# A change to a kernel

A Trainium2 kernel in Tile. Each change is traced through the code before it is run; then its result is given, and at the end why.

## The inputs

The reference program's inputs, by name, type and shape:

~~~text
x: float32 [4, 512, 64, 64]
L0_conv_w_qkv: float32 [192, 512]
L0_conv_w_out: float32 [512, 64]
L0_conv_scale: float32 [1]
L1_conv_router_w: float32 [8, 512]
L1_conv_router_b: float32 [8]
L1_conv_w1: float32 [8, 128, 512, 1, 1]
L1_conv_w2: float32 [8, 128, 128, 3, 3]
L1_conv_w3: float32 [8, 512, 128, 1, 1]
L1_conv_g1: float32 [128]
L1_conv_b1: float32 [128]
L1_conv_m1: float32 [128]
L1_conv_v1: float32 [128]
L1_conv_g2: float32 [128]
L1_conv_b2: float32 [128]
L1_conv_m2: float32 [128]
L1_conv_v2: float32 [128]
L1_conv_g3: float32 [512]
L1_conv_b3: float32 [512]
L1_conv_m3: float32 [512]
L1_conv_v3: float32 [512]
L2_conv_Wq: float32 [64, 512]
L2_conv_bq: float32 [64]
L2_conv_Wk: float32 [64, 512]
L2_conv_bk: float32 [64]
L2_conv_Wv: float32 [512, 512]
L2_conv_bv: float32 [512]
L2_conv_gamma: float32 [1]
L3_conv_w_proj: float32 [1024, 512]
L3_conv_b_proj: float32 [1024]
L3_conv_discount: float32 [512]
L3_conv_gamma: float32 [1]
~~~

## The kernel

This version passes the check below. Parts that the changes do not touch are left out, as marked.

~~~python
from contextlib import ExitStack
import concourse.bass as bass
import concourse.tile as tile
from concourse import mybir
from concourse.masks import make_identity
from concourse._compat import with_exitstack
F32 = mybir.dt.float32
AF = mybir.ActivationFunctionType
ALU = mybir.AluOpType
AX = mybir.AxisListType
PSUM = bass.MemoryType.PSUM
B, C, H, W = 4, 512, 64, 64
P = 128
HW = H * W
NB = 512
NBLK = HW // NB
ROWS = NB // W
KC = C // P
D = 64
NT = HW // P
TPB = NB // P
NPAIR = NBLK // 2
E = 8
NPIECE = KC + 9 + KC
PW = W + 2
BIG = (H + 2) * PW
G1, B1, M1, V1, G2, B2, M2, V2 = range(8)
G3, B3, M3, V3 = 8, 12, 16, 20
BQK, BPROJ, DISC, RB, SCALE, GAM2, GAM3 = 24, 25, 33, 37, 45, 46, 47
# ... lines 30 to 35 stand in the diff
                experts, wqk_t, wv_t, bv, wproj_t, prm, out):
    nc = tc.nc
    const = ctx.enter_context(tc.tile_pool(name="const", bufs=1))
    wlate = ctx.enter_context(tc.tile_pool(name="wlate", bufs=1))
    xpool = ctx.enter_context(tc.tile_pool(name="xpool", bufs=5))
    bigp = ctx.enter_context(tc.tile_pool(name="bigp", bufs=3))
    fourp = ctx.enter_context(tc.tile_pool(name="fourp", bufs=6))
    blkp = ctx.enter_context(tc.tile_pool(name="blkp", bufs=7))
    small = ctx.enter_context(tc.tile_pool(name="small", bufs=2))
    ps = ctx.enter_context(tc.tile_pool(name="ps", bufs=2, space=PSUM))
    def pair_psum(name):
        return ps.tile([P, 2, NB], F32, tag="s", name=name, bufs=3)
    def bank(name, shape=(P, NB)):
        return ps.tile(list(shape), F32, tag="acc", name=name)
    def four(name):
        return fourp.tile([P, 2, NB], F32, tag="four", name=name)
    def block(name, shape=(P, NB)):
        return blkp.tile(list(shape), F32, tag="blk", name=name)
    def flat(t):
        return t.rearrange("p h n -> p (h n)")
    def late_weights(src, shape, name):
# ... lines 57 to 72 stand in the diff
        return prm_sb[:, i:i + n]
    wout_sb = const.tile([P, C], F32, tag="wout", name="wout_sb")
    for h in range(2):
        nc.sync.dma_start(wout_sb[h * D:(h + 1) * D, :], wout_t)
    router_sb = const.tile([P, KC, E], F32, tag="router", name="router_sb")
    nc.sync.dma_start(router_sb, router_t.rearrange("(kc p) e -> p kc e", p=P))
    wqk_sb = const.tile([P, KC, 2 * D], F32, tag="wqk", name="wqk_sb")
    nc.sync.dma_start(wqk_sb, wqk_t.rearrange("(kc p) o -> p kc o", p=P))
    wv_sb = const.tile([P, KC, C], F32, tag="wv", name="wv_sb")
    nc.sync.dma_start(wv_sb, wv_t.rearrange("(kc p) o -> p kc o", p=P))
    bv_sb = const.tile([P, C], F32, tag="bv", name="bv_sb")
    nc.sync.dma_start(bv_sb, bv.to_broadcast([P, C]))
    nc.gpsimd.tensor_scalar(wv_sb, wv_sb, col(GAM2), None, ALU.mult)
    nc.gpsimd.tensor_scalar(bv_sb, bv_sb, col(GAM2), None, ALU.mult)
    ident = const.tile([P, P], F32, tag="ident", name="ident")
    make_identity(nc, ident)
    ones = const.tile([P, P], F32, tag="ones", name="ones")
    nc.gpsimd.memset(ones, 1.0)
# ... lines 91 to 99 left out
    for j, n, _, _, _, v in groups:
        nc.vector.tensor_scalar(bn_v[:, j:j + n], col(v, n), 1e-5, None, ALU.add)
    nc.scalar.activation(bn_s, bn_v, AF.Sqrt)
    nc.vector.reciprocal(bn_v, bn_s)
    for j, n, g, be, m, _ in groups:
        nc.vector.tensor_tensor(bn_s[:, j:j + n], bn_v[:, j:j + n], col(g, n), ALU.mult)
        nc.vector.tensor_tensor(bn_v[:, j:j + n], bn_s[:, j:j + n], col(m, n), ALU.mult)
        nc.vector.tensor_tensor(bn_t[:, j:j + n], col(be, n), bn_v[:, j:j + n], ALU.subtract)
    stat = const.tile([P, 2, B * NPAIR], F32, tag="stat", name="stat")
    wr_sb = const.tile([P, E], F32, tag="wr", name="wr_sb")
    def router_of_values():
        wo_t = pair_psum("wo_t")
        wot_sb = block("wot_sb")
        for kc in range(KC):
            nc.tensor.transpose(wo_t[:, 0, kc * P:(kc + 1) * P], wout_sb[:, kc * P:(kc + 1) * P], ident)
        nc.vector.tensor_copy(wot_sb, wo_t[:, 0, :])
        for kc in range(KC):
            nc.tensor.matmul(wo_t[:, 1, 0:E], wot_sb[:, kc * P:(kc + 1) * P], router_sb[:, kc, :],
                             start=kc == 0, stop=kc == KC - 1)
        nc.vector.tensor_scalar(wr_sb, wo_t[:, 1, 0:E], col(SCALE), 1.0 / HW, ALU.mult, ALU.mult)
    def layer0(b, xs):
        tc.keep_in_program_order(nc.scalar.preload_act_table_set("natural_log_exp_and_others"))
        ex0 = late_weights(experts[0:KC].rearrange("n p e c -> p n e c"), [P, KC, E, P], f"ex_{b}_0")
        key = bigp.tile([P, HW], F32, tag="big", name=f"key_{b}")
        qv = bigp.tile([P, 2, NPAIR * NB], F32, tag="big", name=f"qv_{b}")
        qry = qv[:, 0, :]
        vt = qv[:, 1, :].rearrange("p (t d) -> p t d", d=D)
        ring4 = bigp.tile([P, 4, 2, NB], F32, tag="big", name=f"ring_{b}")
        ringx = xpool.tile([P, 4, 2, NB], F32, tag="x", name=f"ringx_{b}")
        ring = [ring4[:, i] for i in range(4)] + [ringx[:, i] for i in range(4)]
        ring += [four(f"ring_{b}_{i}") for i in range(8, RING)]
        pool_acc = small.tile([P, KC, NPAIR], F32, tag="pool_acc", name=f"pool_{b}")
# ... lines 132 to 136 left out
        def v_transpose(pr, vv, vsb):
            tr = vv[:, 1, :].rearrange("p (j c) -> p j c", c=P)
            for j in range(TPB):
                nc.tensor.transpose(tr[:, j, :], vsb[:, j * P:(j + 1) * P], ident)
            t0 = pr * 2 * TPB
            nc.vector.tensor_copy(
                vt[:, t0:t0 + 2 * TPB, :].rearrange("p (h j) d -> p j h d", h=2),
                tr.rearrange("p j (h d) -> p j h d", h=2))
        pend = None
        for pr in range(NPAIR):
            kq = pair_psum(f"kq_{b}_{pr}")
            project_in(kq[:, 0, :], 0, pr)
            project_in(kq[:, 1, :], D, pr)
            for h in range(2):
                n0 = (2 * pr + h) * NB
                for to in range(2):
                    nc.scalar.copy(key[to * D:(to + 1) * D, n0:n0 + NB], kq[h * D:(h + 1) * D, 0, :])
            nc.vector.tensor_copy(qry[:, pr * NB:(pr + 1) * NB], kq[:, 1, :])
            vv = pair_psum(f"vv_{b}_{pr}")
            project_in(vv[:, 0, :], 2 * D, pr)
            vsb = block(f"vsb_{b}_{pr}")
# ... lines 158 to 162 left out
        def scores(i):
            pr, kt = divmod(i, NT)
            s = pair_psum(f"s_{b}_{i}")
            for h in range(2):
                r = slice(h * D, (h + 1) * D)
# ... lines 168 to 171 left out
            if kt == 1:
                accs[pr] = four(f"acc_{b}_{pr}")
                nc.vector.tensor_tensor(accs[pr], ring[(i - 1) % RING], p, ALU.add)
            elif kt > 1:
                nc.vector.tensor_tensor(accs[pr], accs[pr], p, ALU.add)
        def values(i):
            pr, kt = divmod(i, NT)
            if kt == 0:
                avs[pr] = bank(f"av_{b}_{pr}")
# ... lines 181 to 185 left out
            if pr < NPAIR - 1:
                av = block(f"avsb_{b}_{pr}")
                nc.scalar.copy(av, avs[pr])
# ... lines 189 to 191 left out
        def sums(pr, early=True):
            av, acc = avs[pr], accs[pr]
            den = bank(f"den_{b}_{pr}")
            for h in range(2):
                nc.tensor.matmul(den[h * D:(h + 1) * D, :], ones[:, 0:D], acc[:, h, :],
                                 start=True, stop=True)
            rec = block(f"rec_{b}_{pr}")
            nc.vector.reciprocal(rec, den)
            o = block(f"o_{b}_{pr}")
            if pr >= NPAIR - 2:
                i = pr - NPAIR + 2
# ... lines 203 to 208 left out
        def sum_range(pr):
            i = b * NPAIR + pr
            nc.vector.tensor_reduce(stat[:, 0, i:i + 1], recs[pr], AX.X, ALU.add)
            nc.vector.tensor_reduce(stat[:, 1, i:i + 1], recs[pr], AX.X, ALU.min)
        def out_product(pr, m):
            y = pair_psum(f"y_{b}_{pr}_{m}")
            for h in range(2):
                r = slice(h * D, (h + 1) * D)
# ... lines 217 to 219 left out
        def add_out(pr, m, y):
            nc.vector.scalar_tensor_tensor(xs[pr][:, m, :], flat(y), col(SCALE), xs[pr][:, m, :],
                                           ALU.mult, ALU.add,
                                           accum_out=pool_acc[:, m, pr:pr + 1] if pr < NPAIR - 2 else None)
# ... lines 224 to 226 left out
        junk = four(f"junk_{b}")
        for pr in range(NPAIR - 2, NPAIR):
            for kc in range(KC):
                nc.scalar.activation(flat(junk), xs[pr][:, kc, :], AF.Copy, accum_out=pool_acc[:, kc, pr:pr + 1])
        groups = [range(i, min(i + RING // 2, NPAIR * NT)) for i in range(0, NPAIR * NT, RING // 2)]
        late = []
        for g, group in enumerate(groups):
# ... lines 234 to 240 left out
            for _ in range(2):
                if late and late[0][0] < g:
                    late.pop(0)[1]()
            for i in groups[g - 1]:
                pr = values(i)
                if pr is not None:
                    late.append((g, lambda pr=pr: sums(pr)))
                    if pr < NPAIR - 2:
                        late += [(g + 1, lambda pr=pr, m=m: out_step(pr, m)) for m in range(KC)]
        assert not [t for t in late if t[0] < len(groups) - 1], late
        pooled = small.tile([P, KC], F32, tag="pooled", name=f"pooled_{b}")
        nc.vector.tensor_reduce(pooled, pool_acc, AX.X, ALU.add)
        nc.vector.tensor_scalar(pooled, pooled, 1.0 / HW, None, ALU.mult)
        base = small.tile([P, E], F32, tag="base", name=f"base_{b}")
        nc.vector.tensor_scalar(base, router_sb[:, 0, :], pooled[:, 0:1], None, ALU.mult)
        for kc in range(1, KC):
# ... lines 257 to 259 left out
        pr = NPAIR - 1
        for i in groups[-1]:
            values(i)
        with tc.manual_schedule(engines={mybir.EngineType.DVE}):
            sums(pr, early=False)
            for m in range(KC):
                y = out_product(pr - 1, m)
                nc.scalar.activation(ring[8 + m], y, AF.Copy, scale=col(SCALE))
# ... lines 268 to 270 left out
            logit = bank(f"logit_{b}", (P, E))
            nc.tensor.matmul(logit, ones, prod, start=True, stop=True)
            rw = small.tile([P, E], F32, tag="rw", name=f"rw_{b}")
            nc.vector.tensor_tensor(rw, logit, col(RB, E), ALU.add)
            nc.scalar.activation(rw, rw, AF.Exp, scale=-1.0)
            nc.vector.tensor_scalar(rw, rw, 1.0, None, ALU.add)
            nc.vector.reciprocal(rw, rw)
            diag = four(f"diag_{b}").rearrange("p h (e c) -> p (h e) c", c=P)
            for e in range(E):
                nc.vector.tensor_scalar(diag[:, e, :], ident, rw[:, e:e + 1], None, ALU.mult)
            ys.append(out_product(pr, 2))
            add_out(pr, 0, ys[0])
            mix = bank(f"mix_{b}", (P, KC, P))
            for e in range(E):
                nc.tensor.matmul(mix, diag[:, e, :], ex0[:, :, e, :], start=e == 0, stop=e == E - 1)
            ys.append(out_product(pr, 3))
            for m in range(1, KC):
                add_out(pr, m, ys[m])
            for m in range(KC):
                xm = xs[pr - 1][:, m, :]
                nc.vector.tensor_tensor(xm, xm, flat(ring[8 + m]), ALU.add)
# ... lines 292 to 300 stand in the diff
            nc.sync.dma_start(ex[:, 0:n], experts[j:j + n].rearrange("n p e c -> p n e c"))
            acc = wc[:, j:j + n, :]
            nc.vector.tensor_scalar(acc, ex[:, 0:n, 0, :], rw[:, 0:1], None, ALU.mult)
            for e in range(1, E):
                nc.vector.scalar_tensor_tensor(acc, ex[:, 0:n, e, :], rw[:, e:e + 1], acc,
                                               ALU.mult, ALU.add)
        mix_experts(4, 3, bigp, "big")
        mix_experts(7, 3, xpool, "x")
        mix_experts(10, 3, bigp, "big")
        wl = wlate.tile([P, 2 * HW // 2], F32, tag="late", name=f"wl_{b}")
        v05 = wl[:, 0:HW // 2].rearrange("p (k n) -> p k n", k=2)
        taps = wl[:, HW // 2:HW // 2 + 15 * P].rearrange("p (k d c) -> p k d c", k=5, d=3)
        g0, g1, g2 = (wc[:, KC:KC + 9, :].rearrange("p (d x) c -> p x d c", x=3)[:, i] for i in range(3))
        u5 = g2
        part = block(f"part_{b}", (P, 4, P))[:, 0:3, :]
        nc.scalar.activation(taps[:, 0], g0, AF.Copy, scale=0.25)
        for k, c0, c1 in ((1, -1 / 6, 1 / 6), (3, 1 / 24, -1 / 12)):
            c2 = -1 / 6 if k == 1 else 1 / 6
            nc.scalar.activation(part, g0, AF.Copy, scale=c0)
# ... lines 320 to 322 left out
        h1 = bigp.tile([P, H + 2, PW], F32, tag="big", name=f"h1_{b}")
        for edge in (0, PW - 1):
            nc.gpsimd.memset(h1[:, 1:H + 1, edge:edge + 1], 0.0)
        v14 = xpool.tile([P, 4, HW // 4], F32, tag="x", name=f"v14_{b}")
        for pr in range(NPAIR):
            y = pair_psum(f"c1_{b}_{pr}")
# ... lines 329 to 332 left out
            rows = h1[:, 1 + 2 * pr * ROWS:1 + 2 * (pr + 1) * ROWS, :]
            nc.scalar.activation(rows[:, :, 1:1 + W], y.rearrange("p h (r w) -> p (h r) w", w=W), AF.Relu,
                                 bias=bn_t[:, 0:1], scale=bn_s[:, 0:1])
            d = [rows[:, :, j:j + W - 3:4] for j in range(6)]
            n0, n1 = pr * NB // 2, (pr + 1) * NB // 2
            def plane(v):
                return v.rearrange("p (r t) -> p r t", t=W // 4)
            def add(to, u, c, v):
                nc.vector.scalar_tensor_tensor(to, u, c, v, ALU.mult, ALU.add)
            t4 = block(f"t4_{b}_{pr}", (P, 2, NB // 2))
            t2 = block(f"t2_{b}_{pr}", (P, 2, NB // 2))
            tb, ta, te, td = (plane(t[:, i]) for t in (t4, t2) for i in range(2))
# ... lines 345 to 349 left out
            nc.vector.tensor_tensor(v2, ta, tb, ALU.subtract)
            nc.vector.tensor_tensor(te, d[3], d[1], ALU.subtract)
            nc.vector.tensor_tensor(td, d[4], d[2], ALU.subtract)
# ... lines 353 to 356 left out
            nc.vector.tensor_tensor(ta, d[5], d[3], ALU.subtract)
            add(v5, te, -4.0, ta)
            if pr == 1:
                mix_experts(13, 4, bigp, "big")
        def conv2(pr):
            ym = pair_psum(f"c2_{b}_{pr}").rearrange("p h (k n) -> p (h k) n", k=2)
            ye = bank(f"c2e_{b}_{pr}", (P, 2, NB // 2))
            c0, n = pr * NB // 2, W // 4
            for k, y in ((1, ym[:, 0]), (2, ym[:, 2]), (3, ym[:, 1]), (4, ym[:, 3]), (0, ye[:, 0]), (5, ye[:, 1])):
                v = v05[:, k // 5, :] if k % 5 == 0 else v14[:, k - 1, :]
                for dy in (1, 0, 2):
                    a, z = c0 + (dy - 1) * n, c0 + (dy - 1) * n + NB // 2
                    lo, hi = max(a, 0), min(z, HW // 4)
                    u = u5[:, dy, :] if k == 5 else taps[:, k, dy, :]
                    nc.tensor.matmul(y[:, lo - a:hi - a], u, v[:, lo:hi], start=dy == 1, stop=dy == 2)
            sp, dq = (block(f"{n}_{b}_{pr}", (P, 2, NB // 2)) for n in ("sp", "dq"))
            nc.scalar.copy(sp, ym[:, 2:4])
            nc.vector.tensor_tensor(dq, ym[:, 0:2], sp, ALU.subtract)
            nc.vector.tensor_tensor(sp, ym[:, 0:2], sp, ALU.add)
            yy = four(f"yy_{b}_{pr}").rearrange("p h (k n) -> p (h k) n", k=2)
# ... lines 377 to 381 left out
            h2 = four(f"h2_{b}_{pr}")
            nc.scalar.activation(flat(h2).rearrange("p (n j) -> p n j", j=4), yy.rearrange("p j n -> p n j"),
                                 AF.Relu, bias=bn_t[:, 1:2], scale=bn_s[:, 1:2])
            return h2
        def conv3(pr, h2):
            for m in range(KC):
                y = pair_psum(f"c3_{b}_{pr}_{m}")
                for h in range(2):
                    nc.tensor.matmul(y[:, h, :], wc[:, KC + 9 + m, :], h2[:, h, :], start=True, stop=True)
# ... lines 391 to 398 stand in the diff
        kts = {}
        def features(w, pair):
            z = pair_psum(f"z_{b}_{w}_{pair[0]}")
            for i, pr in enumerate(pair):
                for kc in range(KC):
                    for h in range(2):
                        nc.tensor.matmul(z[h * D:(h + 1) * D, i, :], wqk_sb[:, kc, w * D:(w + 1) * D],
                                         xs[pr][:, kc, h * NB:(h + 1) * NB], start=kc == 0, stop=kc == KC - 1)
            return lambda: softplus(w, pair, z)
        def softplus(w, pair, z):
            i = 2 * (len(kts) // 2 % 2)
            e, u = sp[:, i], sp[:, i + 1]
            pos, ln = four(f"pos_{b}_{w}_{pair[0]}"), four(f"ln_{b}_{w}_{pair[0]}")
            nc.scalar.activation(e, z, AF.Abs, bias=col(BQ2 + w))
            nc.scalar.activation(pos, z, AF.Relu, bias=col(BQ2 + w))
            nc.scalar.activation(e, e, AF.Exp, scale=-1.0)
            nc.vector.tensor_scalar(u, e, 1.0, None, ALU.add)
            nc.scalar.activation(ln, u, AF.Ln)
            nc.vector.scalar_tensor_tensor(u, u, -1.0, e, ALU.add, ALU.subtract)
            nc.vector.tensor_tensor(pos, pos, ln, ALU.add)
            for i, pr in enumerate(pair):
                if w:
                    k = block(f"k_{b}_{pr}")
                    nc.vector.scalar_tensor_tensor(k, pos[:, i, :], 1.0, u[:, i, :], ALU.mult, ALU.subtract,
                                                   accum_out=ks[:, pr:pr + 1])
                    kts[w, pr] = k
                else:
                    nc.vector.tensor_tensor(qs[:, pr, :], pos[:, i, :], u[:, i, :], ALU.subtract)
                    kts[w, pr] = None
        def key_transpose(pair):
            ktr = pair_psum(f"ktr_{b}_{pair[0]}")
            for i, pr in enumerate(pair):
                for j in range(TPB):
                    nc.tensor.transpose(ktr[:, i, j * P:(j + 1) * P], kts[1, pr][:, j * P:(j + 1) * P], ident)
            kt = four(f"kt_{b}_{pair[0]}")
            nc.vector.tensor_copy(kt, ktr)
            for i, pr in enumerate(pair):
                kts[pr] = kt[:, i, :].rearrange("p (j c) -> p j c", c=P)
        moved = []
        def move(pr, j):
            xtr = pair_psum(f"xtr_{b}_{pr}_{j}")
# ... lines 440 to 443 left out
            xt = four(f"xt_{b}_{pr}_{j}")
            (nc.scalar.copy if j % 2 or (pr > 1 and j) else nc.vector.tensor_copy)(xt, xtr)
            moved.append(xt)
        def products(pr, between=()):
            between = list(between)
            for j in range(TPB):
                t = pr * TPB + j
                if j + 2 < TPB:
                    move(pr, j + 2)
                elif between:
                    between.pop(0)()
                xt = moved.pop(0)
                for h in range(2):
                    nc.tensor.matmul(g[h * D:(h + 1) * D, :], kts[pr][:, j, h * D:(h + 1) * D], xt[:, h, :],
                                     start=t == 0, stop=t == NPAIR * TPB - 1)
        def ahead(pr):
            return [lambda j=j: move(pr, j) for j in range(2)]
        h2 = {0: conv2(0), 1: conv2(1)}
        conv3(0, h2[0])
# ... lines 463 to 469 stand in the diff
        with tc.manual_schedule(engines={mybir.EngineType.DVE}):
            key_transpose((0, 1))
            rest()
        for step in ahead(0):
            step()
        conv3(3, h2[3])
        products(0, ahead(1))
        features(1, (2, 3))()
        products(1, ahead(2))
        rest = features(0, (2, 3))
        def normed(pr):
            den = bank(f"den2_{b}_{pr}")
            nc.tensor.matmul(den, kbd, qs[:, pr, :], start=True, stop=True)
            nrm = block(f"nrm_{b}_{pr}")
            nc.vector.reciprocal(nrm, den)
            nc.vector.tensor_tensor(qs[:, pr, :], qs[:, pr, :], nrm, ALU.mult)
        with tc.manual_schedule(engines={mybir.EngineType.DVE}):
            kfold = bank(f"kfold_{b}", (P, NPAIR))
# ... lines 488 to 490 left out
            for h in range(2):
                r = slice(h * D, (h + 1) * D)
                nc.vector.tensor_scalar(kbd[r, r], ones[r, 0:D], ksum[r, :], 1e-6, ALU.mult, ALU.add)
            key_transpose((2, 3))
            rest()
        normed(0)
        products(2, ahead(3))
        normed(1)
        products(3, [lambda: normed(2)])
        g_sb = block(f"gsb_{b}", (P, C))
        nc.scalar.copy(g_sb, g)
        gk = pair_psum(f"gk_{b}")
        for kc in range(KC):
            nc.tensor.matmul(gk[:, 0, kc * P:(kc + 1) * P], g_sb[:, kc * P:(kc + 1) * P], fold,
                             start=True, stop=True)
        gt = block(f"gt_{b}", (P, KC, P))
        nc.scalar.copy(gt, gk[:, 0, :].rearrange("p (kc c) -> p kc c", c=P))
        normed(3)
        kvp = gk[:, 1, :]
        for kc in range(KC):
            nc.tensor.matmul(kvp, gt[:, kc, :], wv_sb[:, kc, :], start=kc == 0, stop=kc == KC - 1)
        kv = small.tile([P, C], F32, tag="kv", name=f"kv_{b}", bufs=1)
        nc.vector.scalar_tensor_tensor(kv, bv_sb, ksum, kvp, ALU.mult, ALU.add)
        def add_values(pr, ms=range(KC)):
            for m in ms:
                y = pair_psum(f"wv_{b}_{pr}_{m}")
                for h in range(2):
                    r = slice(h * D, (h + 1) * D)
                    nc.tensor.matmul(y[:, h, :], kv[r, m * P:(m + 1) * P], qs[r, pr, :],
# ... lines 520 to 581 stand in the diff
    fit = small.tile([P, 2], F32, tag="fit", name="fit", bufs=1)
    nc.vector.tensor_scalar(fit[:, 0:1], ends[:, 0:1], 1.0 / SUM_LO, None, ALU.is_le)
    nc.vector.tensor_scalar(fit[:, 1:2], ends[:, 1:2], 1.0 / SUM_HI, None, ALU.is_ge)
    nc.vector.tensor_tensor(fit[:, 0:1], fit[:, 0:1], fit[:, 1:2], ALU.mult)
    cnt = bank("cnt", (1, 2))
    nc.tensor.matmul(cnt, fit[:, 0:1], ones[:, 0:2], start=True, stop=True)
    nc.vector.tensor_copy(fits, cnt)
@with_exitstack
def general(ctx: ExitStack, tc: tile.TileContext, x, wqkv_t, wout_t, router_t,
                experts, wqk_t, wv_t, bv, wproj_t, prm, out):
    nc = tc.nc
    const = ctx.enter_context(tc.tile_pool(name="g_const", bufs=1))
    xpool = ctx.enter_context(tc.tile_pool(name="g_xpool", bufs=5))
    bigp = ctx.enter_context(tc.tile_pool(name="g_bigp", bufs=3))
    expp = ctx.enter_context(tc.tile_pool(name="g_expp", bufs=2))
    blkp = ctx.enter_context(tc.tile_pool(name="g_blkp", bufs=2))
# ... lines 598 to 603 left out
    def load_x(b):
        tiles = []
        for kc in range(KC):
            t = xpool.tile([P, HW], F32, tag="x", name=f"x_{b}_{kc}")
            nc.sync.dma_start(t, x[b, kc * P:(kc + 1) * P, :])
            tiles.append(t)
        return tiles
    wqkv_sb = const.tile([P, KC, 3 * D], F32, tag="wqkv", name="wqkv_sb")
    nc.scalar.dma_start(wqkv_sb, wqkv_t.rearrange("(kc p) o -> p kc o", p=P))
    xs = load_x(0)
    prm_sb = const.tile([P, NPRM], F32, tag="prm", name="prm_sb")
    nc.scalar.dma_start(prm_sb, prm)
    wout_sb = const.tile([D, C], F32, tag="wout", name="wout_sb")
# ... lines 617 to 621 left out
    wv_sb = const.tile([P, KC, C], F32, tag="wv", name="wv_sb")
    nc.scalar.dma_start(wv_sb, wv_t.rearrange("(kc p) o -> p kc o", p=P))
    bv_sb = const.tile([D, C], F32, tag="bv", name="bv_sb")
    nc.scalar.dma_start(bv_sb, bv.to_broadcast([D, C]))
    wproj_sb = const.tile([P, KC, 2 * C], F32, tag="wproj", name="wproj_sb")
    nc.scalar.dma_start(wproj_sb, wproj_t.rearrange("(kc p) o -> p kc o", p=P))
    def col(i, n=1):
        return prm_sb[:, i:i + n]
    ident = const.tile([P, P], F32, tag="ident", name="ident")
    make_identity(nc, ident)
    ones = const.tile([P, P], F32, tag="ones", name="ones")
    nc.gpsimd.memset(ones, 1.0)
# ... lines 634 to 637 left out
    for j, n, _, _, _, v in groups:
        nc.vector.tensor_scalar(bn_v[:, j:j + n], col(v, n), 1e-5, None, ALU.add)
    nc.scalar.activation(bn_s, bn_v, AF.Sqrt)
    nc.vector.reciprocal(bn_v, bn_s)
    for j, n, g, be, m, _ in groups:
        nc.vector.tensor_tensor(bn_s[:, j:j + n], bn_v[:, j:j + n], col(g, n), ALU.mult)
        nc.vector.tensor_tensor(bn_v[:, j:j + n], bn_s[:, j:j + n], col(m, n), ALU.mult)
        nc.vector.tensor_tensor(bn_t[:, j:j + n], col(be, n), bn_v[:, j:j + n], ALU.subtract)
    inner = const.tile([P, ROWS, W], F32, tag="inner", name="inner")
    nc.gpsimd.memset(inner, 1.0)
    nc.gpsimd.memset(inner[:, :, 0:1], 0.0)
    def layer0(b, xs):
        key = bigp.tile([D + 1, HW], F32, tag="big", name=f"key_{b}")
        qry = bigp.tile([D + 1, HW], F32, tag="big", name=f"qry_{b}")
        vt = bigp.tile([P, NT, P], F32, tag="big", name=f"vt_{b}")
# ... lines 653 to 655 left out
        def v_transpose(nb, vsb):
            tr = ps.tile([P, TPB, D], F32, tag="tr", name=f"vtr_{b}_{nb}")
            for j in range(TPB):
                nc.tensor.transpose(tr[:, j, :], vsb[:, j * P:(j + 1) * P], ident[:D, :D])
            nc.vector.tensor_copy(vt[:, nb * TPB:(nb + 1) * TPB, 0:D], tr)
        pend = None
        for nb in range(NBLK):
            blk = slice(nb * NB, (nb + 1) * NB)
# ... lines 664 to 669 left out
            nc.scalar.copy(key[0:D, blk], kq[0:D, :])
            nc.vector.tensor_copy(qry[0:D, blk], kq[D:P, :])
            vsb = blkp.tile([D, NB], F32, tag="t0", name=f"vsb_{b}_{nb}")
            nc.scalar.copy(vsb, vp)
# ... lines 674 to 683 left out
        def max_end(qb, mx):
            neg = small.tile([P, TPB], F32, tag="neg", name=f"neg_{b}_{qb}")
            nc.vector.tensor_reduce(neg, mx, AX.X, ALU.max, negate=True)
            tr = ps.tile([1, NB], F32, tag="tr", name=f"mtr_{b}_{qb}")
            for j in range(TPB):
                nc.tensor.transpose(tr[:, j * P:(j + 1) * P], neg[:, j:j + 1], ident)
            nc.vector.tensor_copy(qry[D:D + 1, qb * NB:(qb + 1) * NB], tr)
        def project(qb, av):
            blk = slice(qb * NB, (qb + 1) * NB)
            rec = blkp.tile([D, NB], F32, tag="t1", name=f"rec_{b}_{qb}")
# ... lines 694 to 696 left out
            def finish():
                for m in range(KC):
                    y = ps.tile([P, NB], F32, tag="tr", name=f"y_{b}_{qb}_{m}")
                    nc.tensor.matmul(y, wout_sb[:, m * P:(m + 1) * P], o, start=True, stop=True)
                    nc.vector.scalar_tensor_tensor(
                        xs[m][:, blk], y, col(SCALE), xs[m][:, blk], ALU.mult, ALU.add,
                        accum_out=pool_acc[:, m, qb:qb + 1])
            return finish
        def new_mx(qb):
            return small.tile([P, TPB, NBLK], F32, tag="mx", name=f"mx_{b}_{qb}")
# ... lines 707 to 711 left out
        for qb in range(NBLK):
            blk = slice(qb * NB, (qb + 1) * NB)
# ... lines 714 to 738 left out
    def layer1(b, xs, pool_acc):
        pooled = small.tile([P, KC], F32, tag="pooled", name=f"pooled_{b}")
        nc.vector.tensor_reduce(pooled, pool_acc, AX.X, ALU.add)
        nc.vector.tensor_scalar(pooled, pooled, 1.0 / HW, None, ALU.mult)
        prod = small.tile([P, KC, E], F32, tag="prod", name=f"prod_{b}")
        logit = ps.tile([P, E], F32, tag="tr", name=f"logit_{b}")
        for kc in range(KC):
            nc.vector.tensor_scalar(prod[:, kc, :], router_sb[:, kc, :], pooled[:, kc:kc + 1], None, ALU.mult)
            nc.tensor.matmul(logit, ones, prod[:, kc, :], start=kc == 0, stop=kc == KC - 1)
        rw = small.tile([P, E], F32, tag="rw", name=f"rw_{b}")
        nc.vector.tensor_tensor(rw, logit, col(RB, E), ALU.add)
        nc.scalar.activation(rw, rw, AF.Sigmoid)
        wc = bigp.tile([P, NPIECE, P], F32, tag="big", name=f"wc_{b}")
        for j in range(NPIECE):
# ... lines 753 to 758 left out
        h1 = bigp.tile([P, H + 2, PW], F32, tag="big", name=f"h1_{b}")
        nc.gpsimd.memset(h1[:, 0, :], 0.0)
        nc.gpsimd.memset(h1[:, H + 1, :], 0.0)
        nc.gpsimd.memset(h1[:, 1:H + 1, 0:1], 0.0)
        nc.gpsimd.memset(h1[:, 1:H + 1, PW - 1:PW], 0.0)
        h2 = bigp.tile([P, HW], F32, tag="big", name=f"h2_{b}")
        for nb in range(NBLK):
            blk = slice(nb * NB, (nb + 1) * NB)
# ... lines 767 to 769 left out
            nc.scalar.activation(h1[:, 1 + nb * ROWS:1 + (nb + 1) * ROWS, 1:1 + W],
                                 y.rearrange("p (r w) -> p r w", w=W), AF.Relu,
                                 bias=bn_t[:, 0:1], scale=bn_s[:, 0:1])
        for nb in range(NBLK):
            y = mm_psum(f"c2_{b}_{nb}")
            for t in range(9):
                dy, dx = divmod(t, 3)
                nc.tensor.matmul(y.rearrange("p (r w) -> p r w", w=W), wc[:, KC + t, :],
                                 h1[:, nb * ROWS + dy:(nb + 1) * ROWS + dy, dx:dx + W],
                                 start=t == 0, stop=t == 8)
            nc.scalar.activation(h2[:, nb * NB:(nb + 1) * NB], y, AF.Relu,
                                 bias=bn_t[:, 1:2], scale=bn_s[:, 1:2])
        for nb in range(NBLK):
            blk = slice(nb * NB, (nb + 1) * NB)
            for m in range(KC):
# ... lines 785 to 788 left out
                nc.scalar.activation(xs[m][:, blk], xs[m][:, blk], AF.Relu, bias=bn_t[:, 2 + m:3 + m])
    def layer2(b, xs):
        qk = bigp.tile([P, HW], F32, tag="big", name=f"qk_{b}")
        ks8 = small.tile([P, NBLK], F32, tag="ks8", name=f"ks8_{b}")
        g = ps.tile([D, C], F32, tag="acc", name=f"g_{b}")
        def features(nb):
            blk = slice(nb * NB, (nb + 1) * NB)
# ... lines 796 to 799 left out
            nc.vector.tensor_scalar(pos, z, col(BQK), 0.0, ALU.add, ALU.max)
            e = blkp.tile([P, NB], F32, tag="p", name=f"e_{b}_{nb}", bufs=3)
            nc.scalar.activation(e, z, AF.Abs, bias=col(BQK))
            nc.scalar.activation(e, e, AF.Exp, scale=-1.0)
            u = blkp.tile([P, NB], F32, tag="t1", name=f"u_{b}_{nb}")
            nc.vector.tensor_scalar(u, e, 1.0, None, ALU.add)
            d = blkp.tile([P, NB], F32, tag="t2", name=f"d_{b}_{nb}")
            nc.vector.tensor_scalar(d, u, -1.0, 2.0 ** -23, ALU.add, ALU.max)
            nc.vector.reciprocal(d, d)
            ln = blkp.tile([P, NB], F32, tag="t3", name=f"ln_{b}_{nb}")
# ... lines 810 to 815 left out
        def products(nb):
            ktr = ps.tile([P, TPB, D], F32, tag="tr", name=f"ktr_{b}_{nb}")
            for j in range(TPB):
                n0 = nb * NB + j * P
                nc.tensor.transpose(ktr[:, j, :], qk[D:P, n0:n0 + P], ident[D:P, D:P])
            kt = blkp.tile([P, TPB, D], F32, tag="kt", name=f"kt_{b}_{nb}")
            nc.scalar.copy(kt, ktr)
            def move(j):
# ... lines 824 to 827 left out
                xt = blkp.tile([P, C], F32, tag="xt", name=f"xt_{b}_{nb}_{j}")
                (nc.scalar.copy if j % 2 else nc.vector.tensor_copy)(xt, xtr)
                return xt
            xt = move(0)
            for j in range(TPB):
                nxt = move(j + 1) if j + 1 < TPB else None
                t = nb * TPB + j
                nc.tensor.matmul(g, kt[:, j, :], xt, start=t == 0, stop=t == NT - 1)
                xt = nxt
# ... lines 837 to 846 left out
        nc.vector.tensor_scalar(kbc, ones[0:D, :], ksum, 1e-6, ALU.mult, ALU.add)
        g_sb = blkp.tile([D, C], F32, tag="t0", name=f"gsb_{b}")
        nc.scalar.copy(g_sb, g)
        gtr = ps.tile([P, KC, D], F32, tag="tr", name=f"gtr_{b}")
        for kc in range(KC):
# ... lines 852 to 854 left out
        kvp = ps.tile([D, C], F32, tag="acc", name=f"kvp_{b}")
        for kc in range(KC):
            nc.tensor.matmul(kvp, gt[:, kc, :], wv_sb[:, kc, :], start=kc == 0, stop=kc == KC - 1)
        kv = blkp.tile([D, C], F32, tag="kv", name=f"kv_{b}", bufs=1)
        nc.vector.scalar_tensor_tensor(kv, bv_sb, ksum, kvp, ALU.mult, ALU.add)
        nc.vector.tensor_scalar(kv, kv, prm_sb[0:D, GAM2:GAM2 + 1], None, ALU.mult)
        for nb in range(NBLK):
            blk = slice(nb * NB, (nb + 1) * NB)
            den = ps.tile([P, NB], F32, tag="tr", name=f"den_{b}_{nb}")
            nc.tensor.matmul(den, kbc, qk[0:D, blk], start=True, stop=True)
            nrm = blkp.tile([P, NB], F32, tag="t1", name=f"nrm_{b}_{nb}")
            nc.vector.reciprocal(nrm, den)
            for m in range(KC):
                y = mm_psum(f"wv_{b}_{nb}_{m}")
                nc.tensor.matmul(y, kv[:, m * P:(m + 1) * P], qk[0:D, blk], start=True, stop=True)
                t = blkp.tile([P, NB], F32, tag="t2", name=f"wvt_{b}_{nb}_{m}")
                nc.vector.tensor_tensor(t, y, nrm, ALU.mult)
                nc.gpsimd.tensor_tensor(xs[m][:, blk], xs[m][:, blk], t, ALU.add)
    def layer3(b, xs):
        def scanned(m):
            t = bigp.tile([P, W, H], F32, tag="big", name=f"cols_{b}_{m}")
            tf = t.rearrange("p w h -> p (w h)")
            tv = t.rearrange("p w h -> p h w")
            s = bigp.tile([P, H, W], F32, tag="big", name=f"rows_{b}_{m}")
            sf = s.rearrange("p h w -> p (h w)")
            for nb in range(NBLK):
                blk = slice(nb * NB, (nb + 1) * NB)
                y = mm_psum(f"ps_{b}_{m}_{nb}")
                for kc in range(KC):
                    nc.tensor.matmul(y, wproj_sb[:, kc, C + m * P:C + (m + 1) * P], xs[kc][:, blk],
                                     start=kc == 0, stop=kc == KC - 1)
                nc.scalar.activation(tv[:, nb * ROWS:(nb + 1) * ROWS, :],
                                     y.rearrange("p (h w) -> p h w", w=W), AF.Identity,
                                     bias=col(BPROJ + KC + m))
            disc = blkp.tile([P, NB], F32, tag="t0", name=f"disc_{b}_{m}")
            nc.vector.tensor_scalar(disc, inner.rearrange("p r w -> p (r w)"), col(DISC + m), None, ALU.mult)
            for nb in range(NBLK):
                blk = slice(nb * NB, (nb + 1) * NB)
                nc.vector.tensor_tensor_scan(tf[:, blk], disc, tf[:, blk], 0.0, ALU.mult, ALU.add)
            for nb in range(NBLK):
                blk = slice(nb * NB, (nb + 1) * NB)
                nc.gpsimd.tensor_copy(s[:, nb * ROWS:(nb + 1) * ROWS, :], tv[:, nb * ROWS:(nb + 1) * ROWS, :])
                nc.vector.tensor_tensor_scan(sf[:, blk], disc, sf[:, blk], 0.0, ALU.mult, ALU.add)
                nc.scalar.activation(sf[:, blk], sf[:, blk], AF.Sigmoid)
            return sf
        def gated(m, sf):
            for nb in range(NBLK):
                blk = slice(nb * NB, (nb + 1) * NB)
                y = mm_psum(f"pg_{b}_{m}_{nb}")
                for kc in range(KC):
                    nc.tensor.matmul(y, wproj_sb[:, kc, m * P:(m + 1) * P], xs[kc][:, blk],
                                     start=kc == 0, stop=kc == KC - 1)
                nc.vector.scalar_tensor_tensor(sf[:, blk], y, col(BPROJ + m), sf[:, blk], ALU.add, ALU.mult)
                nc.vector.scalar_tensor_tensor(sf[:, blk], sf[:, blk], col(GAM3), xs[m][:, blk],
                                               ALU.mult, ALU.add)
            nc.gpsimd.dma_start(out[b, m * P:(m + 1) * P, :], sf)
        sf = scanned(0)
        for m in range(KC):
            nxt = scanned(m + 1) if m + 1 < KC else None
            gated(m, sf)
            sf = nxt
    for b in range(B):
        pool_acc = layer0(b, xs)
        layer1(b, xs, pool_acc)
        nxt = load_x(b + 1) if b + 1 < B else None
        layer2(b, xs)
        layer3(b, xs)
        xs = nxt
# ... lines 923 to 931 left out
def kernel(**inputs):
# ... lines 933 to 936 left out
    def rows(v):
# ... lines 938 to 944 left out
    prm = np.concatenate(
        [rows(l1[k]) for k in ("g1", "b1", "m1", "v1", "g2", "b2", "m2", "v2", "g3", "b3", "m3", "v3")]
        + [rows(np.concatenate([a["L2_conv_bq"], a["L2_conv_bk"]])), rows(a["L3_conv_b_proj"]),
           rows(a["L3_conv_discount"]), spread(l1["router_b"]), spread(a["L0_conv_scale"]),
           spread(a["L2_conv_gamma"]), spread(a["L3_conv_gamma"])]
        + [rows(np.concatenate([a[k], a[k]])) for k in ("L2_conv_bq", "L2_conv_bk")], axis=1)
# ... lines 951 to 964 left out
    args = [nc.dram_tensor(k, v.shape, mybir.dt.from_np(v.dtype), kind="ExternalInput").ap()
            for k, v in arrays.items()]
    args.append(nc.dram_tensor("out_dram", (B, C, HW), F32, kind="ExternalOutput").ap())
# ... lines 968 to 971 left out
~~~

## The check

Each version is built for the chip and then run in the instruction-level simulator with its race detector on. The run must end, and the outputs must be finite and agree with the reference within bounds. A version can fail by a data race, a semaphore race, a deadlock, NaN or inf, wrong values, a read of memory that it has not written, or a refusal by the build. The simulator fills memory that was never written with NaN and refuses most reads of bytes that still belong to an earlier tile. Tile gives a tile its slot at its first write; tiles of one tag take their slots in the order in which the code first writes them, while other ready work may be reordered; a deadlock over slots is found when the kernel is built.

## Change 1, to the kernel above

~~~diff
--- before.py
+++ after.py
@@ -30,6 +30,7 @@
 BQ2, BK2 = 48, 49
 NPRM = 50
 RING = 12
+R2 = 2 * ROWS
 SUM_LO, SUM_HI = 1e-26, 1e30
 @with_exitstack
 def unshifted(ctx: ExitStack, tc: tile.TileContext, fits, x, wqkv_t, wout_t, router_t,
@@ -57,16 +58,13 @@
         t = wlate.tile(shape, F32, tag="late", name=name)
         nc.sync.dma_start(t, src)
         return t
-    def load_x(b):
-        tiles = []
-        for pr in range(NPAIR):
-            t = xpool.tile([P, KC, 2 * NB], F32, tag="x", name=f"x_{b}_{pr}")
-            nc.sync.dma_start(t, x[b, :, pr * 2 * NB:(pr + 1) * 2 * NB].rearrange("(kc p) n -> p kc n", p=P))
-            tiles.append(t)
-        return tiles
+    def load_pair(b, pr):
+        t = xpool.tile([P, KC, 2 * NB], F32, tag="x", name=f"x_{b}_{pr}")
+        nc.sync.dma_start(t, x[b, :, pr * 2 * NB:(pr + 1) * 2 * NB].rearrange("(kc p) n -> p kc n", p=P))
+        return t
     wqkv_sb = const.tile([P, KC, 3 * D], F32, tag="wqkv", name="wqkv_sb")
     nc.sync.dma_start(wqkv_sb, wqkv_t.rearrange("(kc p) o -> p kc o", p=P))
-    xs = load_x(0)
+    xs = [load_pair(0, pr) for pr in range(NPAIR)]
     prm_sb = const.tile([P, NPRM], F32, tag="prm", name="prm_sb")
     nc.sync.dma_start(prm_sb, prm)
     def col(i, n=1):
@@ -292,9 +290,9 @@
             sum_range(pr)
         return rw, mix
     def layer1(b, xs, rw, mix):
-        wcq = bigp.tile([P, NPIECE + 4 * NPAIR, P], F32, tag="big", name=f"wc_{b}")
+        wcq = bigp.tile([P, NPIECE + 1 + 4 * NPAIR, P], F32, tag="big", name=f"wc_{b}")
         wc = wcq[:, 0:NPIECE, :]
-        qs = wcq[:, NPIECE:, :].rearrange("p (a j) c -> p a (j c)", a=NPAIR)
+        qs = wcq[:, NPIECE + 1:, :].rearrange("p (a j) c -> p a (j c)", a=NPAIR)
         nc.scalar.copy(wc[:, 0:KC, :], mix)
         def mix_experts(j, n, pool, tag):
             ex = pool.tile([P, 4, E, P], F32, tag=tag, name=f"ex_{b}_{j}")
@@ -391,8 +389,8 @@
                 xm = xs[pr][:, m, :]
                 nc.vector.scalar_tensor_tensor(xm, flat(y), bn_s[:, 2 + m:3 + m], xm, ALU.mult, ALU.add)
                 nc.scalar.activation(xm, xm, AF.Relu, bias=bn_t[:, 2 + m:3 + m])
-        return conv2, conv3, qs
-    def layer2(b, xs, conv2, conv3, qs):
+        return conv2, conv3, wcq, qs
+    def layer2(b, xs, conv2, conv3, wcq, qs):
         ks = small.tile([P, NPAIR], F32, tag="ks", name=f"ks_{b}")
         g = bank(f"g_{b}", (P, C))
         sp = bigp.tile([P, 4, 2, NB], F32, tag="big", name=f"sp_{b}")
@@ -463,7 +461,7 @@
         h2[2] = conv2(2)
         conv3(1, h2[1])
         h2[3] = conv2(3)
-        wproj_sb = late_weights(wproj_t.rearrange("(kc p) o -> p kc o", p=P), [P, KC, 2 * C], f"wproj_{b}")
+        weights = load_quarters(b)
         features(1, (0, 1))()
         conv3(2, h2[2])
         rest = features(0, (0, 1))
@@ -520,62 +518,151 @@
                                      start=True, stop=True)
                 xm = xs[pr][:, m, :]
                 nc.vector.tensor_tensor(xm, flat(y), xm, ALU.add)
-        return normed, add_values, wproj_sb
-    def layer3(b, xs, normed, add_values, wproj_sb):
-        def scanned(m):
-            s = bigp.tile([P, HW], F32, tag="big", name=f"rows_{b}_{m}")
-            t = bigp.tile([P, W, H], F32, tag="big", name=f"cols_{b}_{m}")
-            disc = flat(four(f"disc_{b}_{m}"))
-            nc.scalar.activation(disc, ones[:, 0:1].to_broadcast([P, 2 * NB]), AF.Copy, scale=col(DISC + m))
-            nc.gpsimd.memset(disc.rearrange("p (r w) -> p r w", w=W)[:, :, 0:1], 0.0)
-            for pr in range(NPAIR):
-                if m == 0 and pr == 0:
-                    add_values(0)
-                blk = slice(pr * 2 * NB, (pr + 1) * 2 * NB)
-                y = pair_psum(f"ps_{b}_{m}_{pr}")
+        return add_values, weights, wcq
+    def load_quarters(b):
+        wq = wlate.tile([P, 4, 2, 2, 2 * P], F32, tag="late", name=f"wq_{b}")
+        sx = xpool.tile([P, 4, 2, 2, 2 * P], F32, tag="x", name=f"sx_{b}")
+        wr = wproj_t.rearrange("(k c p) (s m o) -> k c m p s o", c=2, p=P, s=2, m=2)
+        for q, (m, k) in enumerate(((0, 0), (0, 1), (1, 1), (1, 0))):
+            for c in range(2):
+                nc.sync.dma_start(wq[:, q, c], wr[k, c, m])
+        a11, a12, a22, a21 = (wq[:, q] for q in range(4))
+        s2, s3, s4 = (sx[:, q] for q in range(3))
+        fl = lambda t: t.rearrange("p c s o -> p (c s o)")
+        nc.vector.tensor_tensor(fl(s3), fl(a11), fl(a21), ALU.subtract)
+        nc.vector.tensor_tensor(fl(a21), fl(a21), fl(a22), ALU.add)
+        nc.vector.tensor_tensor(fl(s2), fl(a21), fl(a11), ALU.subtract)
+        nc.vector.tensor_tensor(fl(s4), fl(a12), fl(s2), ALU.subtract)
+        spare = fl(sx[:, 3]).rearrange("p (i n) -> p i n", i=2)
+        nc.gpsimd.memset(fl(sx[:, 3]).rearrange("p (w r) -> p w r", r=R2)[:, :, 0], 0.0)
+        return {1: a11, 2: a12, 3: s4, 4: a22, 5: a21, 6: s2, 7: s3}, spare
+    def layer3(b, xs, add_values, weights, wcq):
+        weights, down = weights
+        carry = wcq[:, KC * TPB:KC * TPB + 2, :].rearrange("p i (m w) -> p (i m) w", w=W)
+        others, rowsums, cols = {}, {}, {}
+        along = wcq[:, 0:KC * TPB, :].rearrange("p (m j) c -> p m (j c)", m=KC)
+        nc.gpsimd.memset(along.rearrange("p m (r w) -> p (m r) w", w=W)[:, :, 0], 0.0)
+        for m in range(KC):
+            nc.scalar.activation(along[:, m, :].rearrange("p (r w) -> p r w", w=W)[:, :, 1:],
+                                 ones[:, 0:1, None].to_broadcast([P, ROWS, W - 1]), AF.Copy, scale=col(DISC + m))
+        def set_down(j):
+            for i in range(2):
+                nc.scalar.activation(down[:, i, :].rearrange("p (w r) -> p w r", r=R2)[:, :, 1:],
+                                     ones[:, 0:1, None].to_broadcast([P, W // 2, R2 - 1]), AF.Copy,
+                                     scale=col(DISC + j + 2 * i))
+            cols["set"] = j
+        def sum_x(pr):
+            t = bigp.tile([P, 4, 2, NB], F32, tag="big", name=f"t_{b}_{pr}")
+            xv = xs[pr].rearrange("p k (h n) -> p k h n", h=2)
+            b11, b12, b21, b22 = xv[:, 0:2, 0], xv[:, 0:2, 1], xv[:, 2:4, 0], xv[:, 2:4, 1]
+            t1, t2, t3, t4 = (t[:, i] for i in range(4))
+            nc.vector.tensor_tensor(t3, b22, b12, ALU.subtract)
+            nc.vector.tensor_tensor(t2, t3, b11, ALU.add)
+            nc.vector.tensor_tensor(t1, b12, b11, ALU.subtract)
+            nc.vector.tensor_tensor(t4, b21, t2, ALU.subtract)
+            others[pr] = {1: b11, 2: b21, 3: b22, 4: t4, 5: t1, 6: t2, 7: t3}
+        class Block:
+            def __init__(self, kind, pr, j):
+                self.kind, self.pr, self.j = kind, pr, j
+                name = f"{b}_{kind}_{pr}_{j}"
+                self.name = name
+                self.x = bank(f"sx_{name}")
+                self.zy = None
+                self.bias = [col(BPROJ + kind * KC + m) for m in (j, j + 2)]
+                self.e = [block(f"e{i}_{name}") for i in range(3)]
+            def product(self, k):
+                if k == 2:
+                    self.zy = pair_psum(f"zy_{self.name}")
+                y = self.x if k in (1, 6, 7, 4) else self.zy[:, 0 if k == 2 else 1, :]
+                w, v = weights[k], others[self.pr][k]
+                for c in range(2):
+                    nc.tensor.matmul(y, w[:, c, self.kind, self.j * P:(self.j + 1) * P], v[:, c, :],
+                                     start=c == 0 and k in (1, 2, 5), stop=c == 1,
+                                     skip_group_check=k not in (1, 2, 5))
+                if k in (1, 6, 7):
+                    i = (1, 6, 7).index(k)
+                    nc.scalar.activation(self.e[i], y, AF.Identity, bias=self.bias[i // 2])
+                elif k == 5:
+                    self.fifth()
+                elif k == 4:
+                    self.fourth()
+        class Sums(Block):
+            def fifth(self):
+                self.s = [flat(four(f"s{i}_{self.name}")) for i in range(2)]
+                nc.vector.tensor_tensor(self.s[1][:, NB:], self.zy[:, 1, :], self.e[2], ALU.add)
+            def fourth(self):
+                nc.scalar.activation(self.s[1][:, :NB], self.x, AF.Identity, bias=self.bias[1])
+            def end(self):
                 for h in range(2):
-                    if m == 0 and pr + 1 < NPAIR:
-                        add_values(pr + 1, (2 * h, 2 * h + 1))
-                    for kc in range(KC):
-                        nc.tensor.matmul(y[:, h, :], wproj_sb[:, kc, C + m * P:C + (m + 1) * P],
-                                         xs[pr][:, kc, h * NB:(h + 1) * NB], start=kc == 0, stop=kc == KC - 1)
-                nc.scalar.activation(s[:, blk], flat(y), AF.Identity, bias=col(BPROJ + KC + m))
-                nc.vector.tensor_tensor_scan(s[:, blk], disc, s[:, blk], 0.0, ALU.mult, ALU.add)
-                rows = s[:, blk].rearrange("p (h w) -> p w h", w=W)
-                r0 = pr * 2 * ROWS
-                nc.scalar.copy(t[:, :, r0:r0 + 2 * ROWS], rows)
-            tf = t.rearrange("p w h -> p (w h)")
-            for c in range(NPAIR):
-                blk = slice(c * 2 * NB, (c + 1) * 2 * NB)
-                nc.vector.tensor_tensor_scan(tf[:, blk], disc, tf[:, blk], 0.0, ALU.mult, ALU.add)
-                c0 = c * 2 * ROWS
-                nc.scalar.activation(s.rearrange("p (h w) -> p w h", w=W)[:, c0:c0 + 2 * ROWS, :],
-                                     t[:, c0:c0 + 2 * ROWS, :], AF.Sigmoid)
-            return s
-        def gated(m, s):
-            for pr in range(NPAIR):
-                blk = slice(pr * 2 * NB, (pr + 1) * 2 * NB)
-                y = pair_psum(f"pg_{b}_{m}_{pr}")
+                    nc.vector.tensor_tensor(self.s[0][:, h * NB:(h + 1) * NB], self.zy[:, h, :], self.e[h], ALU.add)
+                if cols.get("set") != self.j:
+                    set_down(self.j)
+                for i in (1, 0):
+                    m, s = self.j + 2 * i, self.s[i]
+                    for h in range(2):
+                        sh = s[:, h * NB:(h + 1) * NB]
+                        nc.vector.tensor_tensor_scan(sh, along[:, m, :], sh, 0.0, ALU.mult, ALU.add)
+                    sr = s.rearrange("p (r w) -> p w r", w=W)
+                    tf = flat(four(f"t{i}_{self.name}"))
+                    t = tf.rearrange("p (w r) -> p w r", w=W)
+                    nc.scalar.copy(t, sr)
+                    if self.pr > 0:
+                        nc.vector.scalar_tensor_tensor(t[:, :, 0], carry[:, m, :], col(DISC + m), t[:, :, 0],
+                                                       ALU.mult, ALU.add)
+                    for h in range(2):
+                        th = tf[:, h * NB:(h + 1) * NB]
+                        nc.vector.tensor_tensor_scan(th, down[:, i, :], th, 0.0, ALU.mult, ALU.add)
+                    if self.pr < NPAIR - 1:
+                        nc.scalar.copy(carry[:, m, :], t[:, :, R2 - 1])
+                    nc.scalar.activation(sr, t, AF.Sigmoid)
+                rowsums[self.pr, self.j] = self.s
+        class Gates(Block):
+            def fifth(self):
+                self.s = rowsums.pop((self.pr, self.j))
+                nc.vector.tensor_tensor(self.e[2], self.zy[:, 1, :], self.e[2], ALU.add)
+            def fourth(self):
+                s = self.s[1][:, :NB]
+                nc.vector.scalar_tensor_tensor(s, self.x, self.bias[1], s, ALU.add, ALU.mult)
+                s = self.s[1][:, NB:]
+                nc.vector.tensor_tensor(s, s, self.e[2], ALU.mult)
+                self.add_x(1)
+            def end(self):
                 for h in range(2):
-                    for kc in range(KC):
-                        nc.tensor.matmul(y[:, h, :], wproj_sb[:, kc, m * P:(m + 1) * P],
-                                         xs[pr][:, kc, h * NB:(h + 1) * NB], start=kc == 0, stop=kc == KC - 1)
-                nc.vector.scalar_tensor_tensor(s[:, blk], flat(y), col(BPROJ + m), s[:, blk], ALU.add, ALU.mult)
-                nc.vector.scalar_tensor_tensor(s[:, blk], s[:, blk], col(GAM3), xs[pr][:, m, :],
-                                               ALU.mult, ALU.add)
-                nc.sync.dma_start(out[b, m * P:(m + 1) * P, blk], s[:, blk])
-        sf = scanned(0)
-        for m in range(KC):
-            nxt = scanned(m + 1) if m + 1 < KC else None
-            gated(m, sf)
-            sf = nxt
+                    e, s = self.e[h], self.s[0][:, h * NB:(h + 1) * NB]
+                    nc.vector.tensor_tensor(e, self.zy[:, h, :], e, ALU.add)
+                    nc.vector.tensor_tensor(s, s, e, ALU.mult)
+                self.add_x(0)
+            def add_x(self, i):
+                m, s = self.j + 2 * i, self.s[i]
+                nc.vector.scalar_tensor_tensor(s, s, col(GAM3), xs[self.pr][:, m, :], ALU.mult, ALU.add)
+                nc.sync.dma_start(out[b, m * P:(m + 1) * P, self.pr * 2 * NB:(self.pr + 1) * 2 * NB], s)
+        tiles = [(pr, (pr + j) % 2) for pr in range(NPAIR) for j in range(2)]
+        between = {0: [(1, 0), (1, 1)], 1: [(1, 2), (1, 3)], 2: [(2, 0), (2, 1)], 3: [(2, 2), (2, 3)],
+                   4: [(3, 0), (3, 1)], 5: [(3, 2), (3, 3)]}
+        nxt = []
+        add_values(0)
+        sum_x(0)
+        for i in range(len(tiles) + 1):
+            blocks = [Sums(1, *tiles[i])] if i < len(tiles) else []
+            blocks += [Gates(0, *tiles[i - 1])] if i else []
+            todo = list(between.get(i, ()))
+            for n, k in enumerate((1, 2, 6, 7, 5, 4, 3) if len(blocks) > 1 else (1, 2, 6, 5, 7, 4, 3)):
+                for s in blocks:
+                    if n == 1 and todo:
+                        pr, m = todo.pop(0)
+                        add_values(pr, (m,))
+                        if m == KC - 1:
+                            sum_x(pr)
+                    s.product(k)
+            for s in blocks:
+                s.end()
+            if i and i % 2 == 0 and b + 1 < B:
+                nxt.append(load_pair(b + 1, i // 2 - 1))
+        return nxt
     with tc.manual_schedule(engines={mybir.EngineType.PE}):
         for b in range(B):
             convs = layer1(b, xs, *layer0(b, xs))
-            nxt = load_x(b + 1) if b + 1 < B else None
-            tail = layer2(b, xs, *convs)
-            layer3(b, xs, *tail)
-            xs = nxt
+            xs = layer3(b, xs, *layer2(b, xs, *convs))
     ends = small.tile([P, 2], F32, tag="ends", name="ends", bufs=1)
     nc.vector.tensor_reduce(ends[:, 0:1], stat[:, 0, :], AX.X, ALU.add)
     nc.vector.tensor_reduce(ends[:, 1:2], stat[:, 1, :], AX.X, ALU.min)
~~~

### Trace

1. The hunks, in order.
   - `R2 = 2 * ROWS` = 16 is added.
   - `load_x` becomes `load_pair`: tag "x", same shape, one tile per call.
   - `wcq` grows by one piece and `qs` starts at piece 18.
   - `layer1` also returns `wcq`; `layer2` accepts it.
   - The single `late_weights` call becomes `load_quarters(b)`: `wq` in tag "late", `sx` in tag "x", four DVE combinations, one Pool memset.
   - `layer3` is rewritten with `along`, `carry`, `down`, `sum_x` (tag "big"), `Block` (one "acc" bank, one "s" pair, three "blk" tiles), `Sums`, `Gates` and an interleaving loop.
   - The main loop takes the next `xs` from `layer3`.

2. Space. `wcq` has NPIECE = 4+9+4 = 17, so 17+1+16 = 34 pieces x 512 B = 17,408 B. The "big" slot is already set by `h1`, 66 x 66 x 4 = 17,424 B, so it does not grow. `wq` is 4·2·2·256·4 = 16,384 B, the size of the old `wproj` tile (4 x 1024 x 4), and `sx` is also 16,384 B. No pool grows.

3. Do `along`, `carry` and `qs` overlap? `along` takes pieces 0 to 15, `carry` 16 and 17, `qs` 18 to 33: disjoint. `carry` is 2 x 128 = 256 elements, viewed as 4 x 64. The old weights below piece 17 were last read by `conv3`, including piece 16 as `KC + 9 + m` for m = 3. `layer3` overwrites them through the same tile, which Tile tracks.

4. Weight indexing. `wproj_t` is 512 x 1024; `(k c p)` gives k=2 and `(s m o)` gives o=256. `wr[k, c, m]` is [128, 2, 256], matching `wq[:, q, c]`. The order (0,0),(0,1),(1,1),(1,0) of (m,k) gives a11, a12, a22, a21. `s3 = a11-a21` is taken before a21 becomes a21+a22; then `s2` subtracts a11 and `s4 = a12-s2`. These are Winograd's left factors.

5. Right factors. t3 = b22-b12, t2 = t3+b11, t1 = b12-b11, t4 = b21-t2, the last with its sign reversed so that product 4 may be added. Required outputs:
   - C11 = P1+P2
   - C12 = P1+P6+P5+P3
   - C21 = P1+P6+P7+P4
   - C22 = P1+P6+P7+P5

   Bank `x` runs through 1, 6, 7, 4; `zy[:,0]` holds P2; `zy[:,1]` holds P5, then P5+P3. Snapshots `e[0]`, `e[1]`, `e[2]` follow products 1, 6, 7. The algebra closes, provided each snapshot precedes its use.

6. PSUM flags. `start=c == 0 and k in (1, 2, 5)` clears the bits at the first matmul in each of three separate banks. Products 6, 7, 4 add to `x`, and 3 adds to `zy[:,1]`. The Trainium skill's PSUM page says that hardware allows a synchronised read of a partial sum inside a group, so on the chip the snapshots are legal in themselves. Banks: "s" 3 x 2 plus "acc" 2 = 8. Two blocks hold two acc banks and two pairs, leaving one pair for `add_values`.

7. Trip i = 1, two blocks: `Sums` for tile (0,1) and `Gates` for tile (0,0). The order is (1, 2, 6, 7, 5, 4, 3). Product 7 has i = 2 in `(1, 6, 7).index(k)` and writes `e[2]`. Product 5 then calls `fifth`, which reads `self.e[2]`. The write precedes the read for both blocks, so this order is sound.

8. Trip i = 0, one block: `blocks = [Sums(1, *tiles[0])]`, since `if i` is false. Here `len(blocks) > 1` fails and the order is (1, 2, 6, 5, 7, 4, 3). Is `e[2]` written before `fifth` reads it? By hand:
   - k=1 writes `e[0]` with bias[0].
   - k=2 creates `zy` and fills half 0.
   - k=6 writes `e[1]`.
   - k=5 fills `zy[:,1]` and calls `self.fifth()`, whose line is `nc.vector.tensor_tensor(self.s[1][:, NB:], self.zy[:, 1, :], self.e[2], ALU.add)`.
   - k=7 only now issues `nc.scalar.activation(self.e[i], ...)` with i = 2.

   `self.e` is made by `[block(f"e{i}_{name}") for i in range(3)]`: fresh tiles, with nothing in the constructor writing them. The sole writer of `e[2]` in a `Sums` is the k=7 branch. So the DVE add names a tile with no earlier writer.

9. Could scheduling repair this? Dependencies are recorded from traced accesses, and a write traced after a read is a write-after-read. Tile would keep product 7's snapshot after the read, if it orders them at all. The read therefore has no producer on any schedule. A tile takes its slot at its first write, so at this read it owns no bytes. Whatever slot the bytes came from would hold NaN or an earlier "blk" tile, such as those of `layer2`.

10. Last trip, i = 8: `blocks` is one `Gates` for tile 7. Its `fifth` does `tensor_tensor(self.e[2], self.zy[:, 1, :], self.e[2], ALU.add)` before k=7. It again reads an unwritten tile, and k=7 then overwrites the result with U3 alone, so C22 would lack P5. This is a second instance of the same fault, met later.

11. Slots elsewhere. Tag "x" has five: four `xs` and `sx`, the latter taking the slot of `v14` after `conv2(3)`. `load_pair(b+1, 0)` comes at i = 2, after both gates of pair 0. Tag "big": `wcq` plus two `t` tiles. `sum_x(2)` is traced at i = 3, while `t_0` is last read at i = 2. Tag "four" at i = 1: two old sums, two new sums and two `t`, exactly six. Tag "blk": six `e` tiles of seven. No slot cycle shows.

12. Column scan. `down` zeroes r = 0 of each 16-row segment, and scale `DISC + j + 2 * i` matches m. The carry is added to `t[:, :, 0]` for pr > 0 and saved from row 15. `cols["set"]` starts empty, so the first `end` sets `down`; the tile sequence j = 0,1,1,0,0,1,1,0 resets it on each change. Operands in PSUM go to DVE, ACT and PE only; the Pool memsets touch SBUF.

13. Weighing. The add in `fifth` at i = 0 reads `e[2]` before any write exists, on every schedule and in the first `layer3` trip. The wrong C22 at i = 8 is later and shadowed. The builder could instead refuse the read of an unplaced tile or stall on it, but by its nature this is a read of unwritten memory. Forecast: the version fails with a read of memory never written or belonging to another tile.

Verdict before the run: it reads memory that it has not written, or goes out of bounds (chance of passing: 3 in 100).

### Result

The version read memory that it had not written, or went out of bounds.

~~~text
RuntimeError: Attempt to read data for sbuf tensor e2_0_1_0_0_2181 (id: 142) accessed memory that's potentially conflicting with
  - nrm_0_1_2094 (line 54, id: 131)
~~~

## Trying a fix

Step 8 found it: `e2_0_1_0_0_2181` (id 142) is `e[2]` of trip 0, still unplaced, and `nrm_0_1_2094` (line 54, id 131) is the earlier "blk" tile of step 9. With `fifth` called at product 5, the order must put 7 before 5. Separately, trip 0 pops one `todo` entry and drops (1, 1).

~~~diff
--- before.py
+++ after.py
@@ -647,7 +647,7 @@
             blocks += [Gates(0, *tiles[i - 1])] if i else []
             todo = list(between.get(i, ()))
-            for n, k in enumerate((1, 2, 6, 7, 5, 4, 3) if len(blocks) > 1 else (1, 2, 6, 5, 7, 4, 3)):
+            for n, k in enumerate((1, 2, 6, 7, 5, 4, 3)):
                 for s in blocks:
-                    if n == 1 and todo:
+                    if n and todo:
                         pr, m = todo.pop(0)
                         add_values(pr, (m,))
~~~

Both single-block trips now write `e[2]` before `fifth` reads it. With `n and todo`, trip 0 adds (1, 0) and (1, 1) at n = 1 and 2, while two-block trips still empty `todo` at n = 1. At trip 0, tag "s" holds at most `zy` and two short-lived `add_values` pairs, within three. Remaining risks are rounding in the seven-product form and slot use on left-out lines; a pass is likely. Chance of passing: 86 in 100.

The patched version passed the check.

The pass confirms that the reordered one-block trips and the fuller `todo` loop work together under the check, though neither changed line was run alone, and the patched version was not run on a chip. The patch cures both faults without adding a wait as such. It gives up only the separate one-block order, in which product 5 came ahead of product 7. The same order line also serves the last trip, so `Gates` is mended with it.

## Why change 1 failed

The deciding rule is the refusal to read bytes that still belong to an earlier tile; the check states it, and the missing writer is in the code. Before the change, one activation wrote `s[:, blk]` from a whole product ahead of the scan, with no snapshots to order.

The second fault has its own rule: each queued item must be popped before its list is replaced. `todo` is made afresh at every trip, and the old `layer3` reached each `add_values(pr + 1, ...)` by its loop indices.

A chip would be harmed by the first: the add would take leftover bytes for the sum of products 1, 6 and 7, and spoil a quarter of the block; since `carry` is saved from row 15, the error would also pass to the later pairs of the same channels. At the last trip product 7 would overwrite `e[2]`, and the gate would lack product 5. The second would leave `xs[1][:, 1, :]` without its attention values. Both follow from the code; neither was run on a chip.

The trace in hindsight. Step 8 decided it, by walking the one-block order and finding no writer of `e[2]` before `fifth`. One detail is false: step 1 speaks of the single `late_weights` call, but `layer0` also calls it, for `ex0`; only the `wproj` call is replaced. The verdict does not rest on it. The result settles the doubt in step 13: the build neither refused nor stalled, and the simulator met the read. Step 10's second instance, `Gates` at i = 8, has the same cause; the patched version lacks it, because product 7 now precedes product 5 at every trip.

The trace missed one fault: `if n == 1 and todo:` left `add_values(1, (1,))` undone, which would give wrong values once the first fault was mended. The try mended it before any run could show it alone.

To carry over. When some trips of a loop run another number of blocks or another order, walk those trips by hand: check that each snapshot is written before the step that reads it, and that every queued item is popped.
